# A change to a kernel

A Trainium2 kernel in raw Bass. Each change is traced through the code before it is run; then its result is given, and at the end why.

## The inputs

From the reference program:

~~~python
kernel_name = 'mk_decoder_preln_d1_seqx_r4_3ccc3a'
~~~

The reference program's inputs, by name, type and shape:

~~~text
x: float32 [16, 128, 1024]
ctx_4096: float32 [16, 128, 1024]
L0_attn_w_q_down: float32 [1024, 384]
L0_attn_w_q_up_nope: float32 [384, 4096]
L0_attn_w_q_up_rope: float32 [384, 2048]
L0_attn_w_kv_down: float32 [1024, 128]
L0_attn_w_k_rope: float32 [1024, 64]
L0_attn_w_uk: float32 [4096, 128]
L0_attn_w_uv: float32 [4096, 128]
L0_attn_w_out: float32 [4096, 1024]
L0_ffn_k0: bool [1024, 1024]
L0_ffn_s0: float32 []
L0_ffn_k1: bool [1024, 1024]
L0_ffn_s1: float32 []
L0_ffn_k2: bool [1024, 1024]
L0_ffn_s2: float32 []
~~~

## The kernel

This version passes the check below. Parts that the changes do not touch are left out, as marked.

~~~python
from contextlib import ExitStack
import numpy as np
import concourse.bass as bass
from concourse import mybir
F32 = mybir.dt.float32
F32R = mybir.dt.float32r
BF16 = mybir.dt.bfloat16
U8 = mybir.dt.uint8
I32 = mybir.dt.int32
ACT = mybir.ActivationFunctionType
ALU = mybir.AluOpType
AX_X = mybir.AxisListType.X
P = 128
BATCHES, SEQ, D = 16, 128, 1024
TOKENS = BATCHES * SEQ
KT = D // P
HEADS, QL, KVL, DN, DR, DV = 32, 384, 128, 128, 64, 128
QT = QL // P
HALF = DR // 2
QUAD = P // HALF
QUADS = HEADS // QUAD
PAIR = 2
PAIRS = HEADS // PAIR
CH = 512
CHUNKS = TOKENS // CH
BPC = CH // SEQ
GROUPS = 2
CPG = CHUNKS // GROUPS
BPG = BATCHES // GROUPS
# ... lines 30 to 32 left out
HEAD_W = QL + KVL + KVL + D
CQ_HI, CQ_LO = 0, QT * CH
KT_HI, KT_LO = 2 * QT * CH, 2 * QT * CH + CH
KV_HI, KV_LO = KT_LO + CH, KT_LO + 2 * CH
KR_HI, KR_LO = KT_LO + 3 * CH, KT_LO + 4 * CH
PACK = KR_LO + CH
def as_f32(ap):
    return ap.bitcast(F32)
# ... lines 41 to 44 left out
def project(nc, x, w_down, consts, tok_d):
    WC = 5 * P
    ctx = ExitStack()
    with ctx:
# ... lines 49 to 52 left out
        def sem(name):
            return ctx.enter_context(nc.semaphore(name))
# ... lines 55 to 57 left out
        ident = sb("pj_ident", [P, P])
# ... lines 59 to 76 left out
        w_in, const_in, x_in = sem("pj_w_in"), sem("pj_const_in"), sem("pj_x_in")
# ... lines 78 to 86 left out
        x_chunks = x.rearrange("(c b p) d -> c p b d", c=CHUNKS, p=P)
        block = ctx.enter_context(nc.Block())
        @block.sync
        def _(sp):
            sp.dma_start(ident[:], consts["ident"]).then_inc(const_in, 16)
            sp.dma_start(k_tab[:], consts["k_tab"]).then_inc(const_in, 16)
            sp.dma_start(xin[:], x_chunks[0]).then_inc(x_in, 16)
            sp.dma_start(w_raw[:], w_down).then_inc(w_in, 16)
            def store(c):
# ... lines 96 to 98 left out
                sp.dma_start(tok_d[c], as_f32(pack[:])).then_inc(stored, 16)
            with sp.Fori(0, CHUNKS - 1) as c:
                sp.wait_ge(hn_ready, BPC * (c + 1))
                sp.dma_start(xin[:], x_chunks[c + 1]).then_inc(x_in, 16)
                store(c)
            store(CHUNKS - 1)
            sp.wait_ge(stored, 16 * CHUNKS)
        @block.gpsimd
        def _(pool):
            pool.memset(as_f32(pack[DR:P, KR_LO:KR_LO + CH]), 0.0).then_inc(zeroed, 1)
        @block.scalar
        def _(act):
# ... lines 111 to 116 left out
            def chunk(c, last):
# ... lines 118 to 136 left out
                act.activation(pack[:, KV_HI:KV_HI + CH], kv_turned[:], ACT.Copy).then_inc(kv_hi, 1)
                act.wait_ge(rot_ready, c + 1)
                act.activation(pack[0:DR, KR_HI:KR_HI + CH], k_rot[:], ACT.Copy)
                act.activation(pack[DR:P, KR_HI:KR_HI + CH], k_rot[:], ACT.Copy).then_inc(kr_hi, 1)
# ... lines 141 to 144 left out
        def _(dve):
            def normalise(c):
# ... lines 147 to 163 left out
            dve.tensor_tensor(w_lo[:], w_raw[:], as_f32(w_hi[:]), ALU.subtract).then_inc(w_lo_done, 1)
            def chunk(c, last):
                for z in range(2 * BPC):
                    t, half = z // 2, z % 2
                    dve.wait_ge(turn_hi, 2 * BPC * c + z + 1)
                    at = (slice(None), slice(half * 4, half * 4 + 4), slice(t * P, (t + 1) * P))
                    dve.tensor_tensor(hT_lo[at], turned[z % 2][:].rearrange("p (k s) -> p k s", k=4),
                                      as_f32(hT_hi[at]), ALU.subtract).then_inc(turn_lo, 1)
# ... lines 172 to 184 left out
                dve.tensor_tensor(pack[:, KV_LO:KV_LO + CH], kv_turned[:],
                                  as_f32(pack[:, KV_HI:KV_HI + CH]), ALU.subtract).then_inc(kv_lo, 1)
# ... lines 187 to 192 left out
                dve.wait_ge(const_in, 32)
# ... lines 194 to 196 left out
                dve.tensor_tensor(k_rot[:], k_cos[:], k_sin[:], ALU.add).then_inc(rot_ready, 1)
                dve.wait_ge(rot_ready, c + 1)
                dve.wait_ge(kr_hi, c + 1)
                dve.tensor_tensor(pack[0:DR, KR_LO:KR_LO + CH], k_rot[:],
                                  as_f32(pack[0:DR, KR_HI:KR_HI + CH]), ALU.subtract).then_inc(kr_lo, 1)
# ... lines 202 to 205 left out
        def _(pe):
            pe.wait_ge(const_in, 32)
# ... lines 208 to 241 left out
def absorb(nc, w_heads, w_rope, wabs_d, wvo_d, wqr_d):
    ctx = ExitStack()
    with ctx:
        def sb(name, shape, dt=F32):
            return ctx.enter_context(nc.sbuf_tensor(name, shape, dt))
        def sem(name):
            return ctx.enter_context(nc.semaphore(name))
        UK, UV, OUT = QL, QL + KVL, QL + 2 * KVL
        raw = [sb(f"ab_raw{i}", [P, PAIR, HEAD_W]) for i in range(2)]
        hi = [sb(f"ab_hi{i}", [P, PAIR, HEAD_W], F32R) for i in range(2)]
        lo = [sb(f"ab_lo{i}", [P, PAIR, HEAD_W], F32R) for i in range(2)]
# ... lines 253 to 255 left out
        rope = sb("ab_rope", [P, 2, QT, 2, P], F32R)
# ... lines 257 to 259 left out
        rope_in, rope_hi, rope_lo, rope_out = (sem(f"ab_rope_{n}") for n in ("in", "hi", "lo", "out"))
# ... lines 261 to 267 left out
        def _(sp):
            with sp.Fori(0, QUADS) as q:
                sp.wait_ge(rope_lo, q)
# ... lines 271 to 275 left out
        def _(pool):
            with pool.Fori(0, QUADS) as q:
                pool.wait_ge(rope_lo, q + 1)
                pool.dma_start(wqr_d[q], as_f32(rope[:])).then_inc(rope_out, 16)
                for i in range(PPQ):
                    pool.wait_ge(abs_lo, PAIR * (PPQ * q + i + 1))
                    pool.dma_start(wabs_d[PPQ * q + i], as_f32(wabs[i][:])).then_inc(out_done[i], 16)
                    pool.wait_ge(vo_lo, 2 * PAIR * (PPQ * q + i + 1))
                    pool.dma_start(wvo_d[PPQ * q + i], as_f32(wvo[i][:])).then_inc(out_done[i], 16)
            pool.wait_ge(rope_out, 16 * QUADS)
            for i in range(PPQ):
                pool.wait_ge(out_done[i], 32 * QUADS)
        @block.scalar
        def _(act):
            with act.Fori(0, QUADS) as q:
                act.wait_ge(rope_in, 16 * (q + 1))
                act.wait_ge(rope_out, 16 * q)
                act.activation(rope[:, 0], rope_raw[:], ACT.Copy).then_inc(rope_hi, 1)
                for i in range(PPQ):
                    act.wait_ge(raw_in[i], 16 * (q + 1))
                    act.wait_ge(vo_ready, 2 * PAIR * PPQ * q)
                    act.activation(hi[i][:], raw[i][:], ACT.Copy).then_inc(split_hi, 1)
# ... lines 298 to 309 left out
        def _(dve):
            with dve.Fori(0, QUADS) as q:
                dve.wait_ge(rope_hi, q + 1)
                dve.tensor_tensor(rope[:, 1], rope_raw[:], as_f32(rope[:, 0]), ALU.subtract).then_inc(rope_lo, 1)
                for i in range(PPQ):
                    dve.wait_ge(split_hi, PPQ * q + i + 1)
                    dve.tensor_tensor(lo[i][:], raw[i][:], as_f32(hi[i][:]), ALU.subtract).then_inc(split_lo, 1)
                for i in range(PPQ):
                    for h in range(PAIR):
# ... lines 319 to 321 left out
                        dve.tensor_tensor(wabs[i][:, 1, :, cols], abs_bank[h][:],
                                          as_f32(wabs[i][:, 0, :, cols]), ALU.subtract).then_inc(abs_lo, 1)
                        for c in range(2):
                            cols = slice(c * CH, (c + 1) * CH)
                            dve.wait_ge(vo_hi, 2 * (PAIR * PPQ * q + n) + c + 1)
                            dve.tensor_tensor(wvo[i][:, 1, h, cols], vo_bank[2 * h + c][:],
                                              as_f32(wvo[i][:, 0, h, cols]), ALU.subtract).then_inc(vo_lo, 1)
        @block.tensor
        def _(pe):
            with pe.Fori(0, QUADS) as q:
                for i in range(PPQ):
                    pe.wait_ge(split_lo, PPQ * q + i + 1)
                    for h in range(PAIR):
# ... lines 335 to 341 left out
                        for k in range(QT):
                            ins = three_passes(pe, abs_bank[h][:, k, :],
                                               hi[i][:, h, k * P:(k + 1) * P], lo[i][:, h, k * P:(k + 1) * P],
                                               hi[i][:, h, UK:UV], lo[i][:, h, UK:UV], True, True)
                        ins.then_inc(abs_ready, 1)
                        for c in range(2):
                            cols = slice(OUT + c * CH, OUT + (c + 1) * CH)
                            ins = three_passes(pe, vo_bank[2 * h + c][:], hi[i][:, h, UV:OUT], lo[i][:, h, UV:OUT],
                                               hi[i][:, h, cols], lo[i][:, h, cols], True, True)
                            ins.then_inc(vo_ready, 1)
# ... lines 352 to 358 stand in the diff
            return ctx.enter_context(nc.sbuf_tensor(name, shape, dt))
        def bank(name):
            return ctx.enter_context(nc.psum_tensor(name, [P, CH], F32))
        def sem(name):
            return ctx.enter_context(nc.semaphore(name))
        tok = sb("at_tok", [P, CPG, PACK], F32R)
        acc = sb("at_acc", [P, BPG, D])
# ... lines 366 to 369 left out
        qrope = [sb(f"at_qrope{c}", [P, QUAD, CH], F32R) for c in range(CPG)]
# ... lines 371 to 380 left out
        ident = sb("at_ident", [P, P])
        ident_b = sb("at_ident_b", [P, P], BF16)
        mask = sb("at_mask", [P, SEQ])
        mask_b = sb("at_mask_b", [P, SEQ], BF16)
        cos = sb("at_cos", [P, SEQ])
        sin = sb("at_sin", [P, SEQ])
        qbank = [bank(f"at_qbank{i}") for i in range(2)]
# ... lines 388 to 394 stand in the diff
        qrope_in = [sem(f"at_qrope_in{c}") for c in range(CPG)]
        const_cast = sem("at_const_cast")
        ql_mm, ql_hi, ql_lo = sem("at_ql_mm"), sem("at_ql_hi"), sem("at_ql_lo")
        rope_mm, rope_cs, rope_sum = sem("at_rope_mm"), sem("at_rope_cs"), sem("at_rope_sum")
        rope_hi, rope_lo = sem("at_rope_hi"), sem("at_rope_lo")
        score_ready, max_ready, exp_ready = sem("at_score_ready"), sem("at_max_ready"), sem("at_exp_ready")
        rsum_ready, probs_ready = sem("at_rsum_ready"), sem("at_probs_ready")
        turn_ready, pT_hi_done, pT_lo_done = sem("at_turn_ready"), sem("at_pT_hi_done"), sem("at_pT_lo_done")
        value_ready, val_hi_done, val_lo_done = (sem(f"at_{n}") for n in ("value_ready", "val_hi_done", "val_lo_done"))
        out_ready = sem("at_out_ready")
        added = sem("at_added")
        def batch_cols(s, bl):
            b = 2 * (s % 2) + bl
# ... lines 408 to 507 stand in the diff
                          start=True, stop=False)
                for bl in range(2):
                    cols = batch_cols(s, bl)
                    def key(part):
                        return tok[:, c, part + cols.start:part + cols.stop]
                    for h in range(PAIR):
                        j = bl * PAIR + h
# ... lines 515 to 518 left out
                        pe.matmul(out, q_hi, key(KT_HI), start=False, stop=False)
                        pe.matmul(out, q_hi, key(KT_LO), start=False, stop=False)
                        pe.matmul(out, q_lo, key(KT_HI), start=False, stop=False)
                        pe.matmul(out, q_rope, key(KR_HI), start=False, stop=False)
                        ins = pe.matmul(out, q_rope, key(KR_LO), start=False, stop=last)
                ins.then_inc(score_ready, 1)
            def turn(m, s):
                pe.wait_ge(probs_ready, STEPS * m + s + 1)
# ... lines 527 to 534 stand in the diff
                    at = slice(bl * PAIR * SEQ, (bl + 1) * PAIR * SEQ)
                    ins = three_passes(pe, value[:, at], tok[:, c, KV_HI + cols.start:KV_HI + cols.stop],
                                       tok[:, c, KV_LO + cols.start:KV_LO + cols.stop],
                                       pT_hi[:, at], pT_lo[:, at], True, True)
                ins.then_inc(value_ready, 1)
            def output(m, s, bl):
                pair, _ = place(s)
                if bl == 0:
                    pe.wait_ge(val_lo_done, STEPS * m + s + 1)
                    pe.wait_ge(wvo_in[pair], 16 * (m + 1))
                for n in range(2):
                    pe.wait_ge(added, 4 * (STEPS * m + s) + 2 * bl + n + 1)
                    for h in range(PAIR):
                        at = slice((bl * PAIR + h) * SEQ, (bl * PAIR + h + 1) * SEQ)
                        cols = slice(n * CH, (n + 1) * CH)
                        ins = three_passes(pe, outb[n][:], val_hi[s % 2][:, at], val_lo[s % 2][:, at],
# ... lines 551 to 583 stand in the diff
            act.activation(ident_b[:], ident[:], ACT.Copy).then_inc(const_cast, 1)
            act.activation(mask_b[:], mask[:], ACT.Copy).then_inc(const_cast, 1)
# ... lines 586 to 597 stand in the diff
            def exps(m, s):
                i = s % 2
                act.wait_ge(max_ready, STEPS * m + s + 1)
                for j in range(PARTS):
                    ins = act.activation(probs[i][:, j, :], score[i][:, j * SEQ:(j + 1) * SEQ], ACT.Exp,
                                         bias=nmax[i][:, j:j + 1], accum_out=sums[i][:, j:j + 1])
                ins.then_inc(exp_ready, 1)
            def turn(m, s):
                act.wait_ge(turn_ready, STEPS * m + s + 1)
                act.activation(pT_hi[:], turned[:], ACT.Copy).then_inc(pT_hi_done, 1)
# ... lines 608 to 636 stand in the diff
                i = s % 2
# ... lines 638 to 665 stand in the diff
            dve.wait_ge(const_in, 64)
            def latent(m, u, h, n):
# ... lines 668 to 677 stand in the diff
                                             table[:].unsqueeze(1).to_broadcast([P, BPC, SEQ]), ALU.mult)
                times(0, 0, cos)
                times(1, 1, sin)
                times(2, 0, sin)
                times(3, 1, cos).then_inc(rope_cs, 1)
            def largest(m, s):
                i = s % 2
                dve.wait_ge(score_ready, STEPS * m + s + 1)
                dve.tensor_reduce(nmax[i][:], score[i][:].rearrange("p (j t) -> p j t", j=PARTS), AX_X, ALU.max,
                                  negate=True).then_inc(max_ready, 1)
            def recip(m, s):
                i = s % 2
                dve.wait_ge(exp_ready, STEPS * m + s + 1)
                dve.reciprocal(rsum[i][:], sums[i][:]).then_inc(rsum_ready, 1)
            def turn(m, s):
                dve.wait_ge(pT_hi_done, STEPS * m + s + 1)
                dve.tensor_tensor(pT_lo[:], turned[:], as_f32(pT_hi[:]), ALU.subtract).then_inc(pT_lo_done, 1)
            def values(m, s):
# ... lines 696 to 738 stand in the diff
    with ctx:
        def sb(name, shape, dt=F32):
            return ctx.enter_context(nc.sbuf_tensor(name, shape, dt))
        def many(n, name, shape, dt=F32):
            return [sb(f"{name}{i}", shape, dt) for i in range(n)]
        def banks(name, n=2):
            return [ctx.enter_context(nc.psum_tensor(f"{name}{i}", [P, CH], F32)) for i in range(n)]
        def sem(name):
            return ctx.enter_context(nc.semaphore(name))
# ... lines 748 to 766 left out
        ident = sb("cr_ident", [P, P])
        turned, score, out = banks("cr_turned"), banks("cr_score"), banks("cr_out")
        pT = banks("cr_pT", 1)[0]
        const_in, power_set = sem("cr_const_in"), sem("cr_power_set")
# ... lines 771 to 773 left out
        names = ("mv_done", "var_done", "rstd_done", "hn_ready", "turn_ready", "turn_hi", "turn_lo",
                 "ctx_hi_done", "ctx_lo_done", "score_ready", "max_ready", "exp_ready", "rtotal_ready", "pT_ready",
                 "pT_hi_done", "pT_lo_done", "out_ready")
        s = {n: sem(f"cr_{n}") for n in names}
        summed = sem("cr_summed")
        x1_b = x1_d.rearrange("(b p) d -> b p d", p=P)
        x2_b = x2_d.rearrange("(b p) d -> b p d", p=P)
        block = ctx.enter_context(nc.Block())
        def batches(eng, opening, turn):
            opening()
            with eng.Fori(0, BATCHES // SETS - 1) as n:
                for i in range(SETS):
                    turn(SETS * n + i, i, n, SETS)
            for i in range(SETS):
                turn(BATCHES - SETS + i, i, BATCHES // SETS - 1, SETS - 1 - i)
        @block.sync
        def _(sp):
            sp.sem_inc(x2_out[SETS - 1], 16)
            def load_x(b, i):
                sp.dma_start(xt[i][:], x1_b[b]).then_inc(x_in[i], 16)
            def load_context(b, i):
                sp.dma_start(ctx_raw[i][:], context[b]).then_inc(c_in[i], 16)
            def opening():
                load_x(0, 0)
                load_context(0, 0)
                sp.dma_start(ident[:], consts["ident"]).then_inc(const_in, 16)
                for b in range(1, SETS):
                    if b < SETS - 1:
                        load_x(b, b)
                    if b < 2:
                        load_context(b, b)
                for b in range(2, SETS):
                    sp.wait_ge(s["ctx_lo_done"], 2 * (b - 1))
                    load_context(b, b % 2)
            def turn(b, i, n, follow):
                if follow >= SETS - 1:
                    sp.wait_ge(x2_out[(i - 1) % SETS], 16 * (n + 1))
                    load_x(b + SETS - 1, (i - 1) % SETS)
                sp.wait_ge(summed, 2 * (b + 1) + 2)
                sp.dma_start(x2_b[b], xt[i][:]).then_inc(x2_out[i], 16)
                if follow >= SETS:
                    sp.wait_ge(s["ctx_lo_done"], 2 * (b + 3))
                    load_context(b + SETS, i % 2)
            batches(sp, opening, turn)
# ... lines 818 to 820 left out
        def _(pool):
            pool.memset(power[:], -0.5).then_inc(power_set, 1)
            pool.wait_ge(power_set, 1)
            def prepare(b, i):
                pool.wait_ge(s["var_done"], b + 1)
                pool.tensor_tensor(rstd[i % 2][:], var[i % 2][:], power[:], ALU.pow).then_inc(s["rstd_done"], 1)
                for part, (lo, hi) in enumerate(CUT):
                    pool.wait_ge(s["ctx_hi_done"], 2 * b + part + 1)
                    pool.tensor_tensor(ctx_lo[i][:, lo:hi], ctx_raw[i % 2][:, lo:hi], as_f32(ctx_hi[i][:, lo:hi]),
                                       ALU.subtract).then_inc(s["ctx_lo_done"], 1)
            def opening():
                prepare(0, 0)
                prepare(1, 1)
            def turn(b, i, n, follow):
                if follow >= 2:
                    prepare(b + 2, (i + 2) % SETS)
            batches(pool, opening, turn)
        @block.scalar
        def _(act):
# ... lines 840 to 849 left out
            def opening():
                cut(0, 0, 1)
                turn_hi(0, 0)
                cut(1, 1, 1)
            def turn(b, i, n, follow):
                act.wait_ge(s["max_ready"], b + 1)
                act.activation(probs[i % 2][:], score[i % 2][:, 0:SEQ], ACT.Exp, bias=nmax[i % 2][:, 0:1],
                               accum_out=total[i % 2][:, 0:1]).then_inc(s["exp_ready"], 1)
                if follow >= 1:
                    turn_hi(b + 1, (i + 1) % 2)
                act.wait_ge(s["pT_ready"], b + 1)
                act.activation(pT_hi[i % 2][:], pT[:, 0:SEQ], ACT.Copy).then_inc(s["pT_hi_done"], 1)
                if follow >= 2:
                    cut(b + 2, (i + 2) % SETS, 2 * n + i // 2 + 2)
            batches(act, opening, turn)
        @block.vector
        def _(dve):
            dve.sem_inc(summed, 2)
            def moments(b, i, n):
# ... lines 869 to 874 left out
                dve.tensor_scalar(var[i % 2][:], mv[i % 2][:, 1:2], EPS, None, ALU.add).then_inc(s["var_done"], 1)
            def normalise(b, i):
                dve.wait_ge(s["rstd_done"], b + 1)
                dve.tensor_scalar(hn[i % 2][:], xt[i][:], mv[i % 2][:, 0:1], rstd[i % 2][:, 0:1],
                                  ALU.subtract, ALU.mult).then_inc(s["hn_ready"], 1)
            def turn_lo(b, i):
                for half in range(2):
                    ks = slice(half * 4, half * 4 + 4)
                    dve.wait_ge(s["turn_hi"], 2 * b + half + 1)
                    dve.tensor_tensor(qT_lo[i][:, ks, :], turned[half][:].rearrange("p (k s) -> p k s", k=4),
                                      as_f32(qT_hi[i][:, ks, :]), ALU.subtract).then_inc(s["turn_lo"], 1)
            def largest(b, i):
                dve.wait_ge(s["score_ready"], b + 1)
                dve.tensor_reduce(nmax[i][:], score[i][:, 0:SEQ], AX_X, ALU.max, negate=True).then_inc(s["max_ready"], 1)
            def opening():
                moments(0, 0, 1)
                normalise(0, 0)
                moments(1, 1, 1)
                turn_lo(0, 0)
                normalise(1, 1)
                largest(0, 0)
            def turn(b, i, n, follow):
# ... lines 897 to 910 left out
                for c in range(2):
                    cols = slice(c * CH, (c + 1) * CH)
                    dve.wait_ge(s["out_ready"], 2 * b + c + 1)
                    dve.scalar_tensor_tensor(out=xt[i][:, cols], in0=out[c][:], scalar=rtotal[i % 2][:, 0:1],
                                             in1=xt[i][:, cols], op0=ALU.mult, op1=ALU.add).then_inc(summed, 1)
            batches(dve, opening, turn)
        @block.tensor
        def _(pe):
            pe.wait_ge(const_in, 16)
# ... lines 920 to 928 left out
            def scores(b, i):
                pe.wait_ge(s["turn_lo"], 2 * (b + 1))
                pe.wait_ge(s["ctx_lo_done"], 2 * b + 1)
                for k in range(KT):
                    cols = slice(D + k * P, D + (k + 1) * P)
                    ins = three_passes(pe, score[i % 2][:, 0:SEQ], qT_hi[i % 2][:, k, :], qT_lo[i % 2][:, k, :],
                                       ctx_hi[i][:, cols], ctx_lo[i][:, cols], k == 0, k == KT - 1)
                ins.then_inc(s["score_ready"], 1)
            def opening():
                turn_hn(0, 0, None)
                scores(0, 0)
            def turn(b, i, n, follow):
                if follow >= 1:
                    turn_hn(b + 1, (i + 1) % 2, 2 * b + 1)
                pe.wait_ge(s["exp_ready"], b + 1)
                pe.transpose(pT[:, 0:SEQ], probs[i % 2][:], ident[:]).then_inc(s["pT_ready"], 1)
                if follow >= 1:
                    scores(b + 1, (i + 1) % SETS)
                pe.wait_ge(s["pT_lo_done"], b + 1)
                pe.wait_ge(s["ctx_lo_done"], 2 * (b + 1))
                for c in range(2):
                    cols = slice(c * CH, (c + 1) * CH)
                    pe.wait_ge(summed, 2 * b + c + 1)
                    three_passes(pe, out[c][:], pT_hi[i % 2][:], pT_lo[i % 2][:], ctx_hi[i][:, cols],
                                 ctx_lo[i][:, cols], True, True).then_inc(s["out_ready"], 1)
            batches(pe, opening, turn)
def feed(nc, x2_d, signs, scales, consts, out_d):
# ... lines 956 to 958 left out
    with ctx:
# ... lines 960 to 963 left out
        def sem(name):
            return ctx.enter_context(nc.semaphore(name))
# ... lines 966 to 976 left out
        ident = sb("ff_ident", [P, P])
# ... lines 978 to 984 left out
        const_in, power_set = sem("ff_const_in"), sem("ff_power_set")
# ... lines 986 to 1002 left out
        def _(sp):
            sp.dma_start(xt[0][:], x2_c[0]).then_inc(x_in[0], 16)
            for to, name in ((ident, "ident"), (sign_mul, "sign_mul"), (sign_add, "sign_add")):
                sp.dma_start(to[:], consts[name]).then_inc(const_in, 16)
            sp.dma_start(scale[:], scales).then_inc(const_in, 16)
# ... lines 1008 to 1024 left out
            for i in range(2):
                sp.wait_ge(y_out[i], 16 * (CHUNKS // 2))
        @block.gpsimd
        def _(pool):
# ... lines 1029 to 1034 left out
            pool.wait_ge(const_in, 64)
# ... lines 1036 to 1042 left out
        def _(act):
            def turn(c, i, t):
                for half in range(2):
                    act.wait_ge(s["turn_ready"], 2 * BPC * c + 2 * t + half + 1)
                    act.activation(act_hi[i][:, half * 4:half * 4 + 4, t * P:(t + 1) * P],
                                   turned[half][:].rearrange("p (k s) -> p k s", k=4), ACT.Copy).then_inc(s["turn_hi"], 1)
            def hidden(c, i, layer):
                to = act_hi[1 - i] if layer == 0 else act_hi[i]
                for m in range(KT):
# ... lines 1052 to 1058 left out
                    act.activation(to[:, m, :], hid[:, m % 2, :], ACT.Copy).then_inc(s["hid_hi"], 1)
# ... lines 1060 to 1065 left out
            act.wait_ge(const_in, 64)
# ... lines 1067 to 1076 left out
        def _(dve):
            def moments(c, i, n):
# ... lines 1079 to 1087 left out
                dve.tensor_scalar(var[:], mv[:, :, 1], EPS, None, ALU.add).then_inc(s["var_done"], 1)
            def normalise(c, i, t):
                if t == 0:
                    dve.wait_ge(s["rstd_done"], c + 1)
                dve.tensor_scalar(hn[:, t % 2, :], xt[i][:, t, :], mv[:, t, 0:1], rstd[:, t:t + 1],
                                  ALU.subtract, ALU.mult).then_inc(s["hn_ready"], 1)
            def turn(c, i, t):
                for half in range(2):
                    at = (slice(None), slice(half * 4, half * 4 + 4), slice(t * P, (t + 1) * P))
                    dve.wait_ge(s["turn_hi"], 2 * BPC * c + 2 * t + half + 1)
                    dve.tensor_tensor(act_lo[i][at], turned[half][:].rearrange("p (k s) -> p k s", k=4),
                                      as_f32(act_hi[i][at]), ALU.subtract).then_inc(s["turn_lo"], 1)
            def hidden(c, i, layer):
                at = 1 - i if layer == 0 else i
# ... lines 1102 to 1137 left out
        def _(pe):
            def turn(c, i, t):
                pe.wait_ge(s["hn_ready"], BPC * c + t + 1)
                for half in range(2):
                    if t:
                        pe.wait_ge(s["turn_lo"], 2 * BPC * c + 2 * (t - 1) + half + 1)
                    for j in range(4):
                        k = half * 4 + j
                        ins = pe.transpose(turned[half][:, j * P:(j + 1) * P], hn[:, t % 2, k * P:(k + 1) * P], ident[:])
                    ins.then_inc(s["turn_ready"], 1)
            def hidden(c, i, layer):
                at = i if layer == 0 else 1 - i
# ... lines 1150 to 1187 left out
def build(nc, a, out):
    def scratch(name, shape):
        return nc.dram_tensor(name, shape, F32, kind="Internal").ap()
    tok_d = scratch("tok_d", [CHUNKS, P, PACK])
# ... lines 1192 to 1194 left out
    x1_d = scratch("x1_d", [TOKENS, D])
# ... lines 1196 to 1201 left out
def constants():
# ... lines 1203 to 1208 left out
    cos, sin = np.cos(angle).astype(np.float32), np.sin(angle).astype(np.float32)
# ... lines 1210 to 1212 left out
    return {
        "ident": np.eye(P, dtype=np.float32),
        "mask": np.where(np.tril(np.ones((SEQ, SEQ), bool)), 0, MASKED).astype(np.float32),
        "cos": np.tile(cos, (QUAD, 1)),
        "sin": np.tile(sin, (QUAD, 1)),
# ... lines 1218 to 1253 left out
~~~

## The check

Each version is built for the chip and then run in the instruction-level simulator with its race detector on. The run must end, and the outputs must be finite and agree with the reference within bounds. A version can fail by a data race, a semaphore race, a deadlock, NaN or inf, wrong values, a read of memory that it has not written, or a refusal by the build. The simulator fills memory that was never written with NaN and refuses most reads of bytes that still belong to an earlier tile.

## Change 1, to the kernel above

~~~diff
--- before.py
+++ after.py
@@ -352,7 +352,8 @@
 def attend(nc, x, tok_d, wabs_d, wvo_d, wqr_d, consts, x1_d):
     STEPS, UNITS, ROPES = 8, 4, CPG
     PARTS = 2 * PAIR
-    USE = [0, 1, 2, 3, 4, 7, 8, 11]
+    ROPE_CHUNK = {2: 0, 4: 1}
+    USE = [0, 1, 2, 5, 6, 9, 10, 11]
     ctx = ExitStack()
     with ctx:
         def sb(name, shape, dt=F32):
@@ -388,7 +389,9 @@
         score = [bank(f"at_score{i}") for i in range(2)]
         turned, value = bank("at_turned"), bank("at_value")
         outb = [bank(f"at_out{i}") for i in range(2)]
-        const_in, tok_in, acc_in, x1_out = (sem(f"at_{n}") for n in ("const_in", "tok_in", "acc_in", "x1_out"))
+        const_in = sem("at_const_in")
+        cq_in, key_in, kv_in, acc_in, x1_out = ([sem(f"at_{n}{c}") for c in range(CPG)]
+                                                for n in ("cq_in", "key_in", "kv_in", "acc_in", "x1_out"))
         wabs_in = [sem(f"at_wabs_in{i}") for i in range(2)]
         wvo_in = [sem(f"at_wvo_in{i}") for i in range(2)]
         wqr_in = sem("at_wqr_in")
@@ -408,100 +411,149 @@
             return slice(b * SEQ, (b + 1) * SEQ)
         def place(s):
             return (s // 2) // CPG % 2, (s // 2) % CPG
-        def slots(one_slot, m, ahead):
-            for s in range(STEPS):
-                one_slot(m, s, STEPS * (1 + ahead))
-        x_groups = x.rearrange("(g b p) d -> g p b d", g=GROUPS, p=P)
-        x1_groups = x1_d.rearrange("(g b p) d -> g p b d", g=GROUPS, p=P)
-        tok_groups = tok_d.rearrange("(g c) p n -> g p c n", g=GROUPS)
+        x_chunks = x.rearrange("(c b p) d -> c p b d", c=CHUNKS, p=P)
+        x1_chunks = x1_d.rearrange("(c b p) d -> c p b d", c=CHUNKS, p=P)
         block = ctx.enter_context(nc.Block())
-        def groups(eng, opening, quad, closing=None):
-            with eng.Fori(0, GROUPS) as g:
-                opening(g)
+        def quads(eng, opening, slot):
+            opening()
+            for g in range(GROUPS):
                 with eng.Fori(0, QUADS - 1) as q:
-                    quad(g * QUADS + q, q, 1)
-                quad(g * QUADS + (QUADS - 1), QUADS - 1, 0)
-                if closing:
-                    closing(g)
+                    for s in range(STEPS):
+                        slot(g * QUADS + q, s, 2 * STEPS, lambda k: g)
+                for s in range(STEPS):
+                    slot(g * QUADS + QUADS - 1, s, 2 * STEPS if g < GROUPS - 1 else STEPS, lambda k: g + k // STEPS)
         @block.sync
         def _(sp):
-            for to, name in ((ident, "ident"), (mask, "mask"), (cos, "cos"), (sin, "sin")):
-                sp.dma_start(to[:], consts[name]).then_inc(const_in, 16)
             def load_wabs(i, q):
                 sp.dma_start(as_f32(wabs[i][:]), wabs_d[2 * q + i]).then_inc(wabs_in[i], 16)
             def load_wvo(i, q):
                 sp.dma_start(as_f32(wvo[i][:]), wvo_d[2 * q + i]).then_inc(wvo_in[i], 16)
             def load_wqr(q):
                 sp.dma_start(as_f32(wqr[:]), wqr_d[q]).then_inc(wqr_in, 16)
+            def load_tokens(g, c, lo, hi, done):
+                sp.dma_start(as_f32(tok[:, c, lo:hi]), tok_d[CPG * g + c][:, lo:hi]).then_inc(done[c], 16)
+            def load_queries(g, c):
+                load_tokens(g, c, CQ_HI, KT_HI, cq_in)
+            def load_keys(g, c):
+                load_tokens(g, c, KT_HI, KV_HI, key_in)
+                load_tokens(g, c, KR_HI, PACK, key_in)
+            def load_values(g, c):
+                load_tokens(g, c, KV_HI, KR_HI, kv_in)
+            def load_x(g, c):
+                sp.dma_start(acc[:, BPC * c:BPC * (c + 1), :], x_chunks[CPG * g + c]).then_inc(acc_in[c], 16)
+            def store_x1(g, c):
+                sp.dma_start(x1_chunks[CPG * g + c], acc[:, BPC * c:BPC * (c + 1), :]).then_inc(x1_out[c], 16)
             def relayout(m, c):
                 sp.wait_ge(rope_lo, 2 * (ROPES * m + c + 1))
                 for h in range(QUAD):
                     for j in range(4):
                         sp.dma_start(as_f32(qrope[c][j * HALF:(j + 1) * HALF, h, :]),
                                      as_f32(rope_parts[h * HALF:(h + 1) * HALF, j, :])).then_inc(qrope_in[c], 16)
-            def opening(g):
-                sp.wait_ge(out_ready, 4 * STEPS * QUADS * g)
-                load_wqr(0)
-                sp.dma_start(as_f32(tok[:]), tok_groups[g]).then_inc(tok_in, 16)
-                load_wabs(0, 0)
-                sp.wait_ge(x1_out, 16 * g)
-                sp.dma_start(acc[:], x_groups[g]).then_inc(acc_in, 16)
-                load_wvo(0, 0)
-                load_wabs(1, 0)
-                load_wvo(1, 0)
-                for c in range(ROPES):
-                    relayout(g * QUADS, c)
-            def quad(m, q, ahead):
-                if not ahead:
-                    return
+            def quad(m, q1, q2, switch):
                 sp.wait_ge(ql_mm, PAIR * (UNITS * m + 2))
-                load_wabs(0, q + 1)
-                sp.wait_ge(rope_mm, ROPES * (m + 1))
-                load_wqr(q + 1)
+                load_wabs(0, q1)
+                if switch:
+                    sp.wait_ge(ql_mm, PAIR * (UNITS * m + 3))
+                    load_queries(switch, 0)
+                    sp.wait_ge(score_ready, STEPS * m + 6)
+                    load_keys(switch, 0)
                 sp.wait_ge(ql_mm, PAIR * (UNITS * m + 4))
-                load_wabs(1, q + 1)
+                load_wabs(1, q1)
+                if switch:
+                    load_queries(switch, 1)
                 sp.wait_ge(out_ready, 4 * (STEPS * m + 4))
-                load_wvo(0, q + 1)
-                for c in range(ROPES):
-                    relayout(m + 1, c)
+                load_wvo(0, q1)
+                relayout(m + 1, 0)
+                if switch:
+                    sp.wait_ge(value_ready, STEPS * m + 6)
+                    load_values(switch, 0)
+                sp.wait_ge(score_ready, STEPS * m + 8)
+                if q2 is not None:
+                    load_wqr(q2)
+                if switch:
+                    load_keys(switch, 1)
+                relayout(m + 1, 1)
+                if switch:
+                    sp.wait_ge(added, 4 * (STEPS * m + 6) + 2)
+                    store_x1(switch - 1, 0)
+                    sp.wait_ge(value_ready, STEPS * m + 8)
+                    load_values(switch, 1)
+                    sp.wait_ge(x1_out[0], 16 * switch)
+                    load_x(switch, 0)
                 sp.wait_ge(out_ready, 4 * STEPS * (m + 1))
-                load_wvo(1, q + 1)
-            def closing(g):
-                sp.wait_ge(added, 4 * STEPS * QUADS * (g + 1) + 2)
-                sp.dma_start(x1_groups[g], acc[:]).then_inc(x1_out, 16)
-            groups(sp, opening, quad, closing)
-            sp.wait_ge(x1_out, 16 * GROUPS)
+                load_wvo(1, q1)
+                if switch:
+                    sp.wait_ge(added, 4 * (STEPS * m + 8) + 2)
+                    store_x1(switch - 1, 1)
+                    sp.wait_ge(x1_out[1], 16 * switch)
+                    load_x(switch, 1)
+            load_wqr(0)
+            load_queries(0, 0)
+            for to, name in ((ident, "ident"), (mask, "mask"), (cos, "cos"), (sin, "sin")):
+                sp.dma_start(to[:], consts[name]).then_inc(const_in, 16)
+            load_wabs(0, 0)
+            load_queries(0, 1)
+            load_keys(0, 0)
+            relayout(0, 0)
+            load_values(0, 0)
+            sp.wait_ge(rope_mm, ROPES)
+            load_wqr(1)
+            relayout(0, 1)
+            load_wvo(0, 0)
+            load_x(0, 0)
+            load_wabs(1, 0)
+            load_keys(0, 1)
+            load_values(0, 1)
+            load_x(0, 1)
+            load_wvo(1, 0)
+            for g in range(GROUPS):
+                more = g < GROUPS - 1
+                with sp.Fori(0, QUADS - 2) as q:
+                    quad(g * QUADS + q, q + 1, q + 2, None)
+                quad(g * QUADS + QUADS - 2, QUADS - 1, 0 if more else None, None)
+                if more:
+                    quad(g * QUADS + QUADS - 1, 0, 1, g + 1)
+            for c in range(CPG):
+                sp.wait_ge(added, 4 * (STEPS * (GROUPS * QUADS - 1) + 6 + 2 * c) + 2)
+                store_x1(GROUPS - 1, c)
+            for c in range(CPG):
+                sp.wait_ge(x1_out[c], 16 * GROUPS)
         @block.tensor
         def _(pe):
             pe.wait_ge(const_cast, 2)
-            def latent(m, u, h, n, ropes, after_rope):
+            def latent(m, u, h, g, n, ropes, latents):
                 pair, c = place(2 * u)
-                before = PAIR * (m * UNITS + u) + h
                 if h == 0:
+                    pe.wait_ge(cq_in[c], 16 * (g + 1))
                     pe.wait_ge(wabs_in[pair], 16 * (m + u // UNITS + 1))
                 pe.wait_ge(rope_cs, ropes)
-                pe.wait_ge(ql_lo, before if after_rope else before - 1)
+                if latents is not None:
+                    pe.wait_ge(ql_lo, latents)
                 cols = slice(h * P, (h + 1) * P)
                 for k in range(QT):
                     ins = three_passes(pe, qbank[n % 2][:], wabs[pair][:, 0, k, cols], wabs[pair][:, 1, k, cols],
                                        tok[:, c, CQ_HI + k * CH:CQ_HI + (k + 1) * CH],
                                        tok[:, c, CQ_LO + k * CH:CQ_LO + (k + 1) * CH], k == 0, k == QT - 1)
                 ins.then_inc(ql_mm, 1)
-            def rope(m, c, n, latents):
+            def rope(m, c, g, n, ropes, latents):
+                pe.wait_ge(cq_in[c], 16 * (g + 1))
                 pe.wait_ge(wqr_in, 16 * (m + 1))
-                pe.wait_ge(rope_cs, ROPES * m + c)
-                pe.wait_ge(ql_lo, latents)
+                if ropes is not None:
+                    pe.wait_ge(rope_cs, ropes)
+                if latents is not None:
+                    pe.wait_ge(ql_lo, latents)
                 for half in range(2):
                     for k in range(QT):
                         ins = three_passes(pe, qbank[(n + half) % 2][:], wqr[:, 0, k, half], wqr[:, 1, k, half],
                                            tok[:, c, CQ_HI + k * CH:CQ_HI + (k + 1) * CH],
                                            tok[:, c, CQ_LO + k * CH:CQ_LO + (k + 1) * CH], k == 0, k == QT - 1)
                 ins.then_inc(rope_mm, 1)
-            def scores(m, s):
+            def scores(m, s, g):
                 pair, c = place(s)
                 u = s // 2
                 pe.wait_ge(ql_lo, PAIR * (UNITS * m + u + 1))
                 if pair == 0 and s % 2 == 0:
+                    pe.wait_ge(key_in[c], 2 * 16 * (g + 1))
                     pe.wait_ge(qrope_in[c], 16 * 16 * (m + s // STEPS + 1))
                 sc = score[s % 2]
                 pe.matmul(sc[:], ident_b[:], mask_b[:].unsqueeze(1).to_broadcast([P, PARTS, SEQ]),
@@ -527,8 +579,9 @@
                 for j in range(PARTS):
                     ins = pe.transpose(turned[:, j * SEQ:(j + 1) * SEQ], probs[s % 2][:, j, :], ident[:])
                 ins.then_inc(turn_ready, 1)
-            def values(m, s):
+            def values(m, s, g):
                 _, c = place(s)
+                pe.wait_ge(kv_in[c], 16 * (g + 1))
                 pe.wait_ge(pT_lo_done, STEPS * m + s + 1)
                 for bl in range(2):
                     cols = batch_cols(s, bl)
@@ -551,33 +604,34 @@
                                            wvo[pair][:, 0, h, cols], wvo[pair][:, 1, h, cols],
                                            h == 0, h == PAIR - 1)
                     ins.then_inc(out_ready, 1)
-            def opening(g):
-                m = g * QUADS
-                pe.wait_ge(tok_in, 16 * (g + 1))
-                rope(m, 0, 0, PAIR * UNITS * m)
+            def opening():
+                rope(0, 0, 0, 0, None, None)
                 for u in range(2):
                     for h in range(PAIR):
-                        latent(m, u, h, PAIR * u + h, ROPES * m + 1, u + h == 0)
-                rope(m, 1, 0, PAIR * (UNITS * m + 2))
-                scores(m, 0)
-                scores(m, 1)
-                turn(m, 0)
-                values(m, 0)
-            def slot(m, s, end):
+                        n = PAIR * u + h
+                        latent(0, u, h, 0, n, 1, n - 1 if n > 1 else None)
+                rope(0, 1, 0, 0, 1, 2 * PAIR)
+                scores(0, 0, 0)
+                scores(0, 1, 0)
+                turn(0, 0)
+                values(0, 0, 0)
+            def slot(m, s, end, of):
                 if s + 1 < end:
                     turn(m, s + 1)
                 if s + 2 < end:
-                    scores(m, s + 2)
+                    scores(m, s + 2, of(s + 2))
                 output(m, s, 0)
+                u = s // 2 + 2
+                latents = PAIR * (UNITS * m + u) + s % 2
+                if u < end // 2:
+                    latent(m, u, s % 2, of(2 * u), USE[s], ROPES * (m + 1) + (s > 2) + (s > 4), latents)
                 if s + 1 < end:
-                    values(m, s + 1)
+                    values(m, s + 1, of(s + 1))
                 output(m, s, 1)
-                if s // 2 + 2 < end // 2:
-                    ropes = ROPES * (m + 1) + (s > 4) + (s > 6)
-                    latent(m, s // 2 + 2, s % 2, USE[s], ropes, s in (0, 5, 7))
-                    if s in (4, 6):
-                        rope(m + 1, (s - 4) // 2, USE[s] + 1, PAIR * (UNITS * m + 2) + s + 1)
-            groups(pe, opening, lambda m, q, ahead: slots(slot, m, ahead))
+                if s in ROPE_CHUNK and end > STEPS:
+                    c = ROPE_CHUNK[s]
+                    rope(m + 1, c, of(STEPS), USE[s] + 1, ROPES * (m + 1) + c, latents + 1)
+            quads(pe, opening, slot)
         @block.scalar
         def _(act):
             act.wait_ge(const_in, 64)
@@ -586,12 +640,10 @@
             def latent(m, u, h, n):
                 act.wait_ge(ql_mm, PAIR * (UNITS * m + u) + h + 1)
                 act.activation(qlat[u % 2][:, 0, h, :], qbank[n % 2][:], ACT.Copy).then_inc(ql_hi, 1)
-            def rope(m, c):
+            def rope(m, c, moved):
                 at = ROPES * m + c
-                if c == 0:
-                    act.wait_ge(qrope_in[1], 256 * m)
-                else:
-                    act.wait_ge(qrope_in[0], 256 * (m + 1))
+                if moved is not None:
+                    act.wait_ge(qrope_in[1 - c], moved)
                 for half in range(2):
                     act.wait_ge(rope_sum, 2 * at + half + 1)
                     act.activation(rope_parts[:, half, :], rope_tmp[:, 2 * half, :], ACT.Copy).then_inc(rope_hi, 1)
@@ -608,29 +660,29 @@
             def values(m, s):
                 act.wait_ge(value_ready, STEPS * m + s + 1)
                 act.activation(val_hi[s % 2][:], value[:], ACT.Copy).then_inc(val_hi_done, 1)
-            def opening(g):
-                m = g * QUADS
-                rope(m, 0)
+            def opening():
+                rope(0, 0, None)
                 for u in range(2):
                     for h in range(PAIR):
-                        latent(m, u, h, PAIR * u + h)
-                rope(m, 1)
-                exps(m, 0)
-                exps(m, 1)
-                turn(m, 0)
-                values(m, 0)
-            def slot(m, s, end):
+                        latent(0, u, h, PAIR * u + h)
+                rope(0, 1, 256)
+                exps(0, 0)
+                exps(0, 1)
+                turn(0, 0)
+                values(0, 0)
+            def slot(m, s, end, of):
                 if s + 1 < end:
                     turn(m, s + 1)
                 if s + 2 < end:
                     exps(m, s + 2)
+                if s // 2 + 2 < end // 2:
+                    latent(m, s // 2 + 2, s % 2, USE[s])
                 if s + 1 < end:
                     values(m, s + 1)
-                if s // 2 + 2 < end // 2:
-                    latent(m, s // 2 + 2, s % 2, USE[s])
-                    if s in (4, 6):
-                        rope(m + 1, (s - 4) // 2)
-            groups(act, opening, lambda m, q, ahead: slots(slot, m, ahead))
+                if s - 1 in ROPE_CHUNK and end > STEPS:
+                    c = ROPE_CHUNK[s - 1]
+                    rope(m + 1, c, 256 * (m + 1 + c))
+            quads(act, opening, slot)
         @block.gpsimd
         def _(pool):
             def normalise(m, s):
@@ -638,28 +690,33 @@
                 pool.wait_ge(rsum_ready, STEPS * m + s + 1)
                 pool.tensor_tensor(probs[i][:], probs[i][:], rsum[i][:].unsqueeze(2).to_broadcast([P, PARTS, SEQ]),
                                    ALU.mult).then_inc(probs_ready, 1)
-            def rope(m, c):
+            def rope_sums(m, c):
                 at = ROPES * m + c
                 pool.wait_ge(rope_cs, at + 1)
                 for half, op in ((0, ALU.subtract), (1, ALU.add)):
                     pool.tensor_tensor(rope_tmp[:, 2 * half, :], rope_tmp[:, 2 * half, :],
                                        rope_tmp[:, 2 * half + 1, :], op).then_inc(rope_sum, 1)
+            def rope_low(m, c):
+                at = ROPES * m + c
                 for half in range(2):
                     pool.wait_ge(rope_hi, 2 * at + half + 1)
                     pool.tensor_tensor(rope_parts[:, 2 + half, :], rope_tmp[:, 2 * half, :],
                                        as_f32(rope_parts[:, half, :]), ALU.subtract).then_inc(rope_lo, 1)
-            def opening(g):
-                m = g * QUADS
-                rope(m, 0)
-                rope(m, 1)
-                normalise(m, 0)
-                normalise(m, 1)
-            def slot(m, s, end):
+            def opening():
+                for c in range(ROPES):
+                    rope_sums(0, c)
+                    rope_low(0, c)
+                normalise(0, 0)
+                normalise(0, 1)
+            def slot(m, s, end, of):
+                finish = s - 1 in ROPE_CHUNK and end > STEPS
+                if finish:
+                    rope_sums(m + 1, ROPE_CHUNK[s - 1])
                 if s + 2 < end:
                     normalise(m, s + 2)
-                if s in (4, 6) and s + 2 < end and end > STEPS:
-                    rope(m + 1, (s - 4) // 2)
-            groups(pool, opening, lambda m, q, ahead: slots(slot, m, ahead))
+                if finish:
+                    rope_low(m + 1, ROPE_CHUNK[s - 1])
+            quads(pool, opening, slot)
         @block.vector
         def _(dve):
             dve.sem_inc(added, 2)
@@ -668,10 +725,10 @@
                 dve.wait_ge(ql_hi, PAIR * (UNITS * m + u) + h + 1)
                 dve.tensor_tensor(qlat[u % 2][:, 1, h, :], qbank[n % 2][:], as_f32(qlat[u % 2][:, 0, h, :]),
                                   ALU.subtract).then_inc(ql_lo, 1)
-            def rope(m, c, n):
-                at = ROPES * m + c
-                dve.wait_ge(rope_mm, at + 1)
-                dve.wait_ge(rope_lo, 2 * at)
+            def rope(m, c, n, used):
+                dve.wait_ge(rope_mm, ROPES * m + c + 1)
+                if used is not None:
+                    dve.wait_ge(rope_lo, used)
                 def times(out, half, table):
                     return dve.tensor_tensor(rope_tmp[:, out, :].rearrange("p (b s) -> p b s", b=BPC),
                                              qbank[(n + half) % 2][:].rearrange("p (b s) -> p b s", b=BPC),
@@ -696,43 +753,44 @@
                 dve.wait_ge(val_hi_done, STEPS * m + s + 1)
                 dve.tensor_tensor(val_lo[s % 2][:], value[:], as_f32(val_hi[s % 2][:]),
                                   ALU.subtract).then_inc(val_lo_done, 1)
-            def add(m, s, bl, n):
+            def add(m, s, bl, n, g):
                 _, c = place(s)
+                if bl == 0 and n == 0:
+                    dve.wait_ge(acc_in[c], 16 * (g + 1))
                 at = acc[:, BPC * c + 2 * (s % 2) + bl, n * CH:(n + 1) * CH]
                 dve.wait_ge(out_ready, 4 * (STEPS * m + s) + 2 * bl + n + 1)
                 dve.tensor_tensor(at, outb[n][:], at, ALU.add).then_inc(added, 1)
-            def opening(g):
-                m = g * QUADS
-                rope(m, 0, 0)
+            def opening():
+                rope(0, 0, 0, None)
                 for u in range(2):
                     for h in range(PAIR):
-                        latent(m, u, h, PAIR * u + h)
-                rope(m, 1, 0)
-                largest(m, 0)
-                largest(m, 1)
-                recip(m, 0)
-                recip(m, 1)
-                turn(m, 0)
-                dve.wait_ge(acc_in, 16 * (g + 1))
-                values(m, 0)
-            def slot(m, s, end):
+                        latent(0, u, h, PAIR * u + h)
+                rope(0, 1, 0, 2)
+                largest(0, 0)
+                largest(0, 1)
+                recip(0, 0)
+                recip(0, 1)
+                turn(0, 0)
+                values(0, 0)
+            def slot(m, s, end, of):
                 if s + 1 < end:
                     turn(m, s + 1)
                 if s + 2 < end:
                     largest(m, s + 2)
-                add(m, s, 0, 0)
+                add(m, s, 0, 0, of(s))
                 if s + 2 < end:
                     recip(m, s + 2)
-                add(m, s, 0, 1)
+                add(m, s, 0, 1, of(s))
+                if s // 2 + 2 < end // 2:
+                    latent(m, s // 2 + 2, s % 2, USE[s])
                 if s + 1 < end:
                     values(m, s + 1)
-                add(m, s, 1, 0)
-                add(m, s, 1, 1)
-                if s // 2 + 2 < end // 2:
-                    latent(m, s // 2 + 2, s % 2, USE[s])
-                    if s in (4, 6):
-                        rope(m + 1, (s - 4) // 2, USE[s] + 1)
-            groups(dve, opening, lambda m, q, ahead: slots(slot, m, ahead))
+                add(m, s, 1, 0, of(s))
+                add(m, s, 1, 1, of(s))
+                if s in ROPE_CHUNK and end > STEPS:
+                    c = ROPE_CHUNK[s]
+                    rope(m + 1, c, USE[s] + 1, 2 * (ROPES * (m + 1) + c))
+            quads(dve, opening, slot)
 def cross(nc, x1_d, context, consts, x2_d):
     SETS = 4
     ctx = ExitStack()
~~~

### Trace

1. Hunks in diff order.
- `USE` becomes [0,1,2,5,6,9,10,11]; `ROPE_CHUNK = {2:0, 4:1}`. Touches `qbank`.
- `tok_in`, `acc_in`, `x1_out` become per-chunk lists `cq_in`, `key_in`, `kv_in`, `acc_in`, `x1_out`.
- `groups`/`slots` become `quads`: one opening, a hardware loop of 15 quads per group if QUADS = 8 gives 7, and a peeled last quad.
- SP: split token loads, `quad(m,q1,q2,switch)`, split stores.
- PE: `latent` moves before `values`; rope at slots 2 and 4.
- ACT, Pool, DVE: same moves; Pool's rope is split into `rope_sums` and `rope_low`.

2. Constants: HEADS 32, QUAD = 128/32 = 4, QUADS 8, CHUNKS 4, CPG 2, GROUPS 2, UNITS 4, ROPES 2. `place(s)`: s 0,1 → pair 0, c 0; 2,3 → pair 0, c 1; 4,5 → pair 1, c 0; 6,7 → pair 1, c 1.

3. qbank sequence per quad. Slots: s0 latent n=0; s1 n=1; s2 n=2 then rope n=3,4 (banks 1,0); s3 n=5 (bank 1); s4 n=6 (bank 0), rope 7,8 (banks 1,0); s5 n=9 (bank 1); s6 n=10 (bank 0); s7 n=11 (bank 1). Period 12 is even, so banks alternate across quads. Does each bank's previous user finish first? PE latent waits `ql_lo >= PAIR*(UNITS*m+u)+s%2`, u = s//2+2, equal to 8m+4+s, the count of all earlier latents. It also waits rope_cs at ROPES*(m+1)+(s>2)+(s>4): s3 wants 2(m+1)+1, the rope of s2; s5 wants +2. Rope waits latents+1, including that slot's own latent, and rope_cs ROPES*(m+1)+c. All prior users are drained.

4. Opening: rope n=0,1 (banks 0,1); latents n=0..3 wait rope_cs 1 and n−1 for n>1: n=2 waits ql_lo 1 (latent 0 in bank 0), n=3 waits 2. Rope(0,1) n=0 waits ql_lo 4. Then slot 0 latent waits rope_cs 2, ql_lo 4. Closed.

5. `rope_cs` increments only on the fourth `times`; DVE instructions complete in FIFO order, and that last one reads bank half 1, so both banks are drained.

6. qlat: `qlat[u%2]` is written by ACT's latent at slot s, u = s//2+2, sharing parity with unit s//2. Can ACT overwrite qlat at slot 0 while scores of step 1 still read it? PE order: scores(0), scores(1), then slot 0: turn(1), scores(2), output, latent. PE's latent MM increments `ql_mm` after scores(1) in program order, since matmuls complete in order; ACT waits on ql_mm. At slot s=0, scores through s+2=2 are done; unit 0 is steps 0,1. At s=1, scores(3) is done. Closed by PE order.

7. scores(m,s+2) at slot 0 needs unit 1: ql_lo 8m+4, met. At slot 2, scores(4) needs unit 2: 8m+6, made at slots 0,1. At slot 6, scores(8) is step 0 of the next quad: `UNITS*m+u+1` with u=4 → 8m+10, made at s=4,5 as units 4 (8m+9, 8m+10). Closed.

8. qrope: scores(8) with c=0 waits `qrope_in[0] >= 256*(m+2)`, and for s=8 `place(8)` gives pair 0, c 0. SP relayout(m+1,0) is preceded by `out_ready >= 4*(8m+4)`, meaning output through step 3 is complete. Does qrope[0] still have readers then? c=0 readers are steps 0,1,4,5. At slot 4 PE issues scores(6), while scores(5) was issued at slot 3 before output(3). out_ready 4*(8m+4) follows output(3,bl1), so scores(5) is complete. Closed. relayout(m+1,1) follows `score_ready >= 8m+8`: steps 2,3,6,7 done. Closed.

9. Does that order deadlock? score_ready 8m+8 comes from scores(7) at slot 5. Scores(8) at slot 6 needs qrope_in[0], issued before that wait; scores(10) in the next quad at slot 0 needs qrope_in[1], issued once slot 5 is done. rope_parts chunk 1: ACT `rope` at slot 5 (s−1=4), waits `qrope_in[0] >= 256*(m+2)` with c=1: 256*(m+1+1). SP issues that relayout after output(3). But it needs `rope_lo >= 2*(2(m+1)+1)`, from Pool at slot 3. Closed. ACT at slot 3, c=0 waits `qrope_in[1] >= 256*(m+1)`, the prior quad's relayout 1. That was issued after score_ready 8(m−1)+8, long past. In ACT slot 5, does stalling block what qrope_in[0] needs? It needs out_ready of step 3 and that `rope_lo` from slot 3, then only DMA. Closed. In a switch, SP first waits `value_ready` 8m+6 only after relayout 0. Closed.

10. Pool: `rope_sums` at slot 3 sits before normalise(5), `rope_low` after. rope_sums needs rope_cs from DVE slot 2's end. DVE rope at slot 2 needs PE rope, at PE slot 2's end, waiting ql_lo of slot 2's latent: DVE does latent before values. Normalise(5) needs recip(5), DVE slot 3. rope_low waits rope_hi, from ACT slot 3's end, after values(4) on ACT. That needs PE values(4) at slot 3, probs(4) normalised at Pool slot 2. Closed. Normalise(6) in slot 4 follows rope_low; PE turn(6) is at slot 5. Closed.

11. rope_tmp reuse: DVE rope c=1 waits `rope_lo >= 2*(2(m+1)+1)`, i.e. chunk 0's Pool lows; c=0 at m+1 waits 4(m+1), every earlier one. In the opening `rope(0,1,0,2)` waits 2. Closed. The two Pool rope_sums feeding rope_low: rope_low waits rope_hi, which waits rope_sum, so same-partition data is complete. Pool writing rope_parts lows while a relayout still reads: rope_hi follows ACT's qrope_in wait. ACT's rope(0,1,256) covers the opening.

12. Opening SP: relayout(0,0) stalls until rope_lo 2; this needs wqr, cq 0 and const, all issued earlier; PE latents need wabs 0 and cq 1, also issued. `wabs_in[1]` is issued after relayout(0,1). rope(0,1) requires ql_lo 4 from units 0,1, pair 0. Closed. `load_wqr(1)` comes after rope_mm 2, overwriting only used data.

13. Wqr in quad: SP waits score_ready 8m+8 before load q2; rope(m+1) reads occur at slots 2 and 4, before scores(7) at slot 5. Count: PE rope(m+1) waits wqr_in 16(m+2). Loads: 0, 1, then one per quad; quad m supplies load m+3. m=6: q2=0; m=7: q2=1; m=14 supplies None after m=8..13 supply q 2..7. Total 16. Closed.

14. wabs: wabs[0] is reloaded after `ql_mm >= 2(4m+2)`=8m+4, units 0,1 used pair 0. Unit 4 at s=4 waits 16(m+2). wabs[1] after 8m+8. Closed. Wvo: pair 0 after steps 0–3, pair 1 after all.

15. Group switch at m=7, q1=0, q2=1, switch=1. cq chunk 0 loads after ql_mm 8m+7. Who reads CQ of chunk 0? Unit 2 (c 0), latents 8m+5, 8m+6; rope(m+1,0), which itself needs new group data (`of(8)`=1). Ql_mm 8m+7 is completed at slot 2's... numbering: ql_mm 8m+4 is present at slot 0's start; slot 0 makes 8m+5 (unit 2), slot 1 8m+6, slot 2 8m+7 (unit 3, c 1). Unit 2 is over. Then PE rope at slot 2 waits cq_in[0] 32: `load_queries(1,0)` is issued on exactly ql_mm 8m+7, made by slot 2's latent before the rope. Closed. Chunk 1: after ql_mm 8m+8 (slot 3). Rope c=1 at slot 4 waits cq_in[1]. But SP must pass `score_ready >= 8m+6` first: scores(5) at slot 3, before its latent. Closed.

16. Keys 0 after score 6; kv 0 after value_ready 8m+6: values(5) at slot 4. Does it gate relayout? Not relayout 0, which it follows. Keys 1 after scores(7); kv 1 after value 8. Scores(8) at slot 6 needs key_in[0] 64, issued. Values(8) at slot 7 needs kv_in[0] 32; issued before score_ready wait. Scores(9) slot 7 has no key wait of its own; same c 0. Values(10) needs kv_in[1], SP after value_ready 8m+8 and `added` 4(8m+6)+2, all slot ≤6 work. Key ranges: PACK order is KT_HI,KT_LO,KV_HI,KV_LO,KR_HI,KR_LO; KT_HI:KV_HI, KR_HI:PACK and KV_HI:KR_HI match. Opening key 16·2 per chunk matches.

17. A shared `key_in[c]` holds two DMAs, wait 32 then 64; the next pair is issued only after scores that waited 32. Full counts. acc: `x1_out[0]` store after step 5's adds, then load_x. DVE add(m+1,0) waits acc_in[0] 32; that depends on the store. PE output waits only `added`. SP waits x1_out[0], DMA only. Steps 6,7 touch acc chunk 1, so chunk 0 is free. `added` threshold: 4(8m+6)+2 is the initial 2 plus all adds through step 5. Closed.

18. `of` in loops: in the Fori it returns g, so the last loop trip's lookahead to quad 7 stays in group g. In the peeled quad of g=0, k//8 selects 1. `slot` for m=15 uses end=8, disabling rope and latent past u=4. `ROPE_CHUNK` gate `end > STEPS` matches on all engines. Python's `s - 1 in ROPE_CHUNK` parses as (s−1) in.

19. DVE latent before values at slot s while PE puts latent after output bl 0: DVE add(0,0), add(0,1), latent, values; PE output0, latent, values, output1. ACT latent then values. PE values(s+1) overwrites `value`; its guard is val_lo_done(s), reached through output(s,0)'s wait. DVE add bank: PE output n waits added 4·step+2bl+n+1, i.e. two back. Consistent.

20. Semaphore waits inside loops use register values of growing m, as in `rope_cs` with Python additions. No semaphore has two racing engines except `added`, whose seed of 2 is from DVE itself. DMA increments on `const_in`: wait 64 of four DMAs. `qrope_in[c]`: 16 DMAs, wait 256; a second batch begins only after `score_ready` or `out_ready`, later than scores that waited. wabs, wvo pairs are single in flight. `wqr_in`: load(1) follows rope_mm 2, which waited 16; q2's load follows ropes that waited the previous one. x1 final waits 32 per chunk; the first store was waited at 16.

21. ACT slot-5 rope follows values(6), which needs PE values(6) at slot 5; DVE slot 4 rope waits rope_lo chunk 0, Pool slot 3. No crossing remains. The riskiest new access is the group-switch overwrite of `tok` chunk 0 queries, closed by `sp.wait_ge(ql_mm, PAIR * (UNITS * m + 3))`. Every checked count is consistent, so a pass is the forecast.

Verdict before the run: it passes the check (chance of passing: 83 in 100).

### Result

The version deadlocked.

~~~text
DeadlockException: Deadlock detected!
simulate(): machine quiescent with 25 timeline(s) still parked — deadlock:
  core 0 I-1399: parked on SemWait { wait: SyncWait { sync_type: semaphore, id: 182, ant_name: Some("at_added"), wait_mode: sem_ge_imm, wait_value: Some(506), wait_reg: None }, receive_overhead_ns: 0 }
  core 0 I-4128: parked on SemWait { wait: SyncWait { sync_type: semaphore, id: 166, ant_name: Some("at_rope_cs"), wait_mode: sem_ge_imm, wait_value: Some(33), wait_reg: None }, receive_overhead_ns: 12 }
  core 0 I-4906: parked on SemWait { wait: SyncWait { sync_type: semaphore, id: 162, ant_name: Some("at_ql_mm"), wait_mode: sem_ge_imm, wait_value: Some(128), wait_reg: None }, receive_overhead_ns: 8 }
  core 0 I-5142: parked on SemWait { wait: SyncWait { sync_type: semaphore, id: 173, ant_name: Some("at_rsum_ready"), wait_mode: sem_ge_imm, wait_value: Some(127), wait_reg: None }, receive_overhead_ns: 35 }
[cut]
~~~

## Trying a fix

The printed part of the message, which is cut, stops in the last quad, m = 15. PE waits for `rope_cs` 33, which is `ROPES * (m + 1) + (s > 2) + (s > 4)` at slot 3: 32 + 1. But `end` is 8 there, so the `end > STEPS` gate skips every rope in slots 2 and 4, and `rope_cs` stops at 2 * 16 = 32. ACT then waits for that latent's `ql_mm` 128, Pool for `rsum_ready` 127 of step 6, and SP for `added` 506 before the last store of chunk 0. The old terms `(s > 4) + (s > 6)` were zero in the four slots where this quad issues latents; the new `(s > 2)` is not. A repair has to count the extra ropes only where they are issued; adding ropes would need weights nobody loads.

~~~diff
--- before.py
+++ after.py
@@ -625,5 +625,6 @@
                 latents = PAIR * (UNITS * m + u) + s % 2
                 if u < end // 2:
-                    latent(m, u, s % 2, of(2 * u), USE[s], ROPES * (m + 1) + (s > 2) + (s > 4), latents)
+                    ahead = (s > 2) + (s > 4) if end > STEPS else 0
+                    latent(m, u, s % 2, of(2 * u), USE[s], ROPES * (m + 1) + ahead, latents)
                 if s + 1 < end:
                     values(m, s + 1, of(s + 1))
~~~

At m = 15 the latents now wait for `rope_cs` 32, which is reached, while all earlier quads keep their counts. Slot 3 needs no rope wait there: its `ql_lo` threshold covers every earlier latent on the bank. The remaining totals fit: `added` ends at 2 + 4 * 128 = 514, and `wabs_in`, `wvo_in` and `wqr_in` each receive sixteen loads. The remaining risk is a race or wrong value that the deadlock hid. Chance of passing: 90 in 100.

The patched version passed the check.

The pass confirms that nothing issued the missing rope increment, and that no race or wrong value lay behind the deadlock for the check to find; the patched version was not run on a chip. The patch cures the fault: the last quad asks only for ropes that exist. It adds no order and gives up no overlap or part of the change. No other printed wait needs mending. The tries' printed numbers recount correctly.

## Why change 1 failed

A cumulative wait may count only increments that are issued, in the same trip or an earlier one or by another engine, and that do not themselves depend on that wait. Here the latent's sole guard is `if u < end // 2:`, while the rope also needs `end > STEPS`, on PE and on DVE alike. The rule comes from the code and the message. Before the change, the last quad's latents stopped after slot 3 and the added terms began at slot 5, and on PE and DVE the ropes stood under the latents' own guard, so no latent counted a rope that was not issued. A chip would hang too, since the increment does not exist; the debugging page of the Trainium skill names unsatisfiable semaphore waits as a usual cause.

The trace in hindsight. Step 3 computed `(s > 2)` as a rope that always precedes the latent of slot 3, and step 18 closed the gate with "matches on all engines" without running s = 3 at m = 15. Both halves were printed: `if s in ROPE_CHUNK and end > STEPS:` and the ungated latent argument.

Other slips: step 15 took `PAIR * (UNITS * m + 3)` as 8m+7; it is 8m+6, reached at slot 1, which still ends unit 2. Step 1 spoke of a loop of 15 quads per group; it is 7 trips plus a peeled quad. Step 13's "load m+3" is right only as an ordinal: quad m loads `wqr` for quad m+2. Step 18's "latent past u=4" is off by one: with `end` = 8 the guard `u < end // 2` already stops u = 4. Step 17's "PE output waits only `added`" leaves out the printed waits for `val_lo_done` and `wvo_in`. Step 21's "No crossing remains" ignored this wait.

To carry over. When producers move to earlier slots of a software-pipelined loop, recount every cumulative wait in the peeled last trip, and check that wherever the wait is issued, every increment it counts is issued too.
